# A change to a kernel

A Trainium2 kernel in raw Bass. Each change is traced through the code before it is run; then its result is given, and at the end why.

## The inputs

From the reference program:

~~~python
kernel_name = 'mk_vit_tower_cls_d1_tok_img256_r4_f965d7'
~~~

The reference program's inputs, by name, type and shape:

~~~text
x: float32 [32, 64, 64, 3]
cls_tok: float32 [1, 1, 64]
L0_tok_fc0_w: float32 [3, 32]
L0_tok_fc0_b: float32 [32]
L0_tok_sw0: float32 [32, 32, 20, 20]
L0_tok_cw0: float32 [32, 32]
L0_tok_cb0: float32 [32]
L0_tok_sw1: float32 [32, 32, 20, 20]
L0_tok_cw1: float32 [32, 32]
L0_tok_cb1: float32 [32]
L0_tok_sw2: float32 [32, 32, 20, 20]
L0_tok_cw2: float32 [32, 32]
L0_tok_cb2: float32 [32]
L0_tok_sw3: float32 [32, 32, 20, 20]
L0_tok_cw3: float32 [32, 32]
L0_tok_cb3: float32 [32]
L0_tok_fc1_w: float32 [32, 64]
L0_tok_fc1_b: float32 [64]
L0_tok_fc2_w: float32 [64, 1]
L0_tok_fc2_b: float32 [1]
L0_attn_w_qkv: float32 [64, 192]
L0_attn_b_qkv: float32 [192]
L0_attn_w_proj: float32 [64, 64]
L0_attn_b_proj: float32 [64]
L0_ffn_gate_w: float32 [64, 64]
L0_ffn_lattice_weights: float32 [64, 64, 64]
L0_ffn_out_w: float32 [64, 64]
L0_ffn_out_b: float32 [64]
L0_ffn_ln_g: float32 [64]
L0_ffn_ln_b: float32 [64]
~~~

## The kernel

This version passes the check below. Parts that the changes do not touch are left out, as marked.

~~~python
from contextlib import ExitStack
import concourse.bass as bass
from concourse import mybir
NIMG, GRID, CH, MODES, LAYERS = 32, 64, 32, 20, 4
FC = 64
RI = 2
B4 = 4
NG = 4
GIMG = B4 * NG
PASSES = NIMG // GIMG
PIX = GRID * GRID
BANK = 512
KYG = MODES // B4
KXD = MODES // B4
MIXB = KYG * KXD
KOUT = RI * MODES
Q = 32
OCT = 8
# ... lines 19 to 24 stand in the diff
SLOT = [0, 1, 2, 3, 4]
LAST = MODES - B4
SPARE = 3
PIXELS_IN_INVERSE = [[], [], [], [2], [3], [0, 1], [4, 5], [6, 7, 8, 9, 10, 11]]
PIXELS_AFTER = [[], [12], [], [], [13], [], [], [14], [], [], [15], [], [], [], [], []]
PIXEL_ORDER = [k for slot in PIXELS_IN_INVERSE + PIXELS_AFTER for k in slot]
def head_pair(k):
    return (2, 4, 6)[k % 3]
def head_banks(p):
    return 2 if p == PASSES - 1 else 1
def pair_of(k):
    return (0, 4, 6)[(k - 2) % 3]
def columns_done(k):
    return max(k, 1)
def pixels_done(k):
    return max(PIXEL_ORDER.index(i) for i in range(k + 1)) + 1
FB = 4
EXPAND_AT = 4
BIAS = CH
DH0 = CH + 1
EH0 = DH0 + KOUT
TABLE = EH0 + 4 * Q
ROWN = 64
TOK = GRID + 1
HEADS, HD = 8, 8
EXPERTS, TOPK = 64, 6
RADIUS = 32
EH = EXPERTS // 2
EPS = 1e-5
NT = NIMG * TOK
BC = 4
NC = NIMG // BC
CT = BC * TOK
NZ = 5
ZT = NT // NZ
VH = HD + 1
LW = EXPERTS + 2
SENTINEL = -3.0e38
LB = 8
LK = NIMG // LB
PAIRS = EXPERTS // 2
OUTPUT_AT = [84, 104, 136]
PROJECT_AT = [n + 2 * i for n in OUTPUT_AT for i in range(LB // BC)]
ADD_AT = [n + 2 for n in PROJECT_AT]
CENTRE_AT = [n + 6 for n in OUTPUT_AT]
FINISH_AT = [n + 12 for n in OUTPUT_AT]
ZR = 6
LN_STEP = 13
ROWS_AT, CHOICE_AT, PARTS_AT = 26, 32, 40
TAIL_STEPS = 52
CHOICE_PAIRS = [None] + [[first + s * span // 12 for s in range(13)] for first, span in ((0, 12), (13, 14), (28, 12))]
# ... lines 76 to 87 left out
class Count:
    def __init__(self, sem, per_turn, unit=1, credit=0):
        self.sem, self.stride, self.unit, self.credit = sem, per_turn * unit, unit, credit
class Steps:
    def __init__(self, eng):
        self.eng, self.turn = eng, 0
    def wait(self, count, done):
        value = self.turn * count.stride + done * count.unit + count.credit
        if value > 0:
            self.eng.wait_ge(count.sem, value)
    def next(self):
        self.turn += 1
def vit_kernel(nc, coords_w, coords_c, expand0, fc0_t, tables, spec_w, fc1_w, fc1_b, fc2_w, fc2_b,
# ... lines 101 to 104 left out
    with ctx:
        def sb(name, shape, dt=F32):
            return ctx.enter_context(nc.sbuf_tensor(name, shape, dt))
        def sem(name):
            return ctx.enter_context(nc.semaphore(name))
        X = sb("X", [128, NG, B4, 4, 4, GRID])
        XC = sb("XC", [128, GIMG, 2, GRID])
        WORK = sb("WORK", [128, 2 * 5120])
        SPEC = sb("SPEC", [128, KYG, MODES, RI * GIMG])
        SW = sb("SW", [128, RING, B4, MODES * CH])
        MIXED = sb("MIXED", [128, MIXB * 128])
        S0 = sb("S0", [128, NOCT * SPW])
        work, spec_mem = WORK[:], SPEC[:].rearrange("p a b c -> p (a b c)")
        pieces = [SW[:, i] for i in range(RING)]
        XPS = sb("XPS", [128, SPARE * 1024])
        pixel_homes = ([work[:, 8192:9216], work[:, 9216:10240]] + [XPS[:, 1024 * i:1024 * i + 1024] for i in range(SPARE)]
                       + [MIXED[:, 1024 * i:1024 * i + 1024] for i in range(3)]
                       + [work[:, 1024 * i:1024 * i + 1024] for i in range(6)] + [XPS[:, 0:1024], XPS[:, 1024:2048]])
        XP = [home.rearrange("p (h u c v) -> p h u c v", h=2, c=CH, v=2) for home in pixel_homes]
        Z = [work[:, at:at + 1024].rearrange("p (y c v) -> p y c v", c=CH, v=2) for at in (8192, 9216, 6144, 7168)]
        COORDS = work[:, 8192:10240].rearrange("p (s h u c v) -> p s h u c v", s=NOCT, h=2, c=CH, v=2)
        ZC = work[:, 0:2048].rearrange("p (s y c v) -> p s y c v", s=NOCT, c=CH, v=2)
        G = work[:, 0:8192].rearrange("p (s b h o v) -> p s b h o v", s=2, b=B4, o=CH, v=2)
        MODE = [m.rearrange("p (y k o) -> p y k o", y=2, o=2 * CH)
                for m in (work[:, 8192:8192 + 2 * MODES * CH], spec_mem[:, 0:2 * MODES * CH])]
        FH = work[:, 4096:8192].rearrange("p (r n) -> p r n", n=BANK)
        HO = work[:, 8192:10240].rearrange("p (a b) -> p a b", a=4)
        DW = sb("DW", [128, 2, 2 * Q])
        EW = sb("EW", [128, 2 * GRID])
        ident = sb("ident", [128, 128])
        TABLES = sb("TABLES", [128, LAYERS, TABLE])
        E0 = sb("E0", [128, OCT, 128])
        F0 = sb("F0", [CH, OCT, Q])
        W0 = sb("W0", [128, OCT, CH])
        W1 = sb("W1", [128, FC])
        B1 = sb("B1", [128, 1])
        W2 = sb("W2", [128, CH])
        B2 = sb("B2", [128, 1])
        WQKVZ, WP = sb("WQKV", [128, 5 * GRID]), sb("WP", [GRID, GRID])
        WQKV = WQKVZ[0:GRID]
        BQK, BV, BP = sb("BQK", [128, 2]), sb("BV", [TOK, GRID]), sb("BP", [TOK, GRID])
        GATE, WO, OB = sb("GATE", [GRID, EXPERTS]), sb("WO", [128, GRID]), sb("OB", [TOK, GRID])
        LNG, LNB = sb("LNG", [TOK, GRID]), sb("LNB", [TOK, GRID])
        HM = sb("HM", [128, HEADS // 2])
        OUTSIDE = sb("OUTSIDE", [TOK, TOK])
        BAND4 = sb("BAND4", [TOK, 4 * TOK])
        T1 = work[:, 0:5120].rearrange("p (s a b) -> p s a b", s=2, a=KOUT)
        TR = work[:, 5120:10240].rearrange("p (r a b c) -> p r a b c", r=2, a=B4, b=MODES)
        PSALL = ctx.enter_context(nc.psum_tensor("PSALL", [128, 8, BANK], F32))
        PS = [PSALL[:, i, :] for i in range(8)]
        spec_bank, mix_bank = PS[2:4], PS[6:8]
        first_consts, consts = sem("columns_dft_loaded"), sem("consts_loaded")
        psum_zeroed, ring_zeroed = sem("psum_zeroed"), sem("weights_ring_zeroed")
        NF = GIMG * FB // 2
        xp_ready, c_full = Count(sem("pixels_on_partitions"), GIMG), Count(sem("columns_full"), columns_done(GIMG - 1))
# ... lines 160 to 165 stand in the diff
        stored = [Count(sem(f"modes_stored{g}"), 1, unit=16) for g in range(NG)]
        straight_in = Count(sem("first_modes_copied"), 1, unit=16 * (KXD + 1))
        pool_straight_in = Count(sem("first_modes_copied_by_pool"), 1, unit=16 * (KXD - 1))
        loaded = [None] + [Count(sem(f"modes_loaded{g}"), 1, unit=32) for g in range(1, NG)]
        ih_full, g_ready = Count(sem("inverse_rows_full"), 2 * NG), Count(sem("inverse_rows_ready"), 4 * NG, credit=4)
        x_full, x_ready = Count(sem("x_full"), 4 * NG, credit=16), Count(sem("x_ready"), 4 * NG, credit=16)
        c0_full, z0_ready = Count(sem("coords_columns_full"), 1), Count(sem("coords_rows_on_partitions"), NOCT)
        s0_full, s0_ready = Count(sem("coords_spectrum_full"), 1), Count(sem("coords_spectrum_ready"), 1)
        w0_full, w0_ready = Count(sem("fc0_pointwise_full"), 1), Count(sem("fc0_pointwise_ready"), 1)
        xw_in, xc_in = Count(sem("coords_pixels_loaded"), 1, unit=16), Count(sem("coords_loaded"), 1, unit=16)
        fc1_full, fc1_ready = Count(sem("fc1_full"), NF), Count(sem("fc1_ready"), NF)
        fc2_full, fc2_ready = Count(sem("fc2_full"), GIMG), Count(sem("fc2_ready"), GIMG)
        ho_out = Count(sem("hidden_stored"), NG, unit=128)
        arena = X[:].rearrange("p g b q c w -> p (g b q c w)")
        H = arena[0:TOK, 0:2048].rearrange("p (b d) -> p b d", b=NIMG)
        Y = arena[0:TOK, 2048:6144].rearrange("p (b t d) -> p b t d", b=NIMG, t=2)
        TMP = arena[0:TOK, 6144:8192].rearrange("p (b d) -> p b d", b=NIMG)
        YT = arena[:, 8192:8192 + NT]
        QTW = arena[:, 10272:10272 + NT + 128]
        QT = QTW[:, 0:NT]
        KT = arena[:, 12352:12352 + NT]
        V = T1[0:TOK, 0].rearrange("p a b -> p (a b)")[:, 0:NIMG * HEADS * VH].rearrange("p (b h e) -> p b h e", b=NIMG, h=HEADS)
        VZ = T1[:, 0].rearrange("p a b -> p (a b)")
        O = T1[0:TOK, 1].rearrange("p a b -> p (a b)")[:, 0:2048].rearrange("p (b d) -> p b d", b=NIMG)
        modes_mem = TR.rearrange("p r a b c -> p (r a b c)")
        sw_mem = SW[:].rearrange("p a b c -> p (a b c)")
        KM = sw_mem[:, 8320:8320 + HEADS * CT].rearrange("p (r h t) -> p r h t", r=2, h=HEADS // 2)
        HT = HEADS * TOK
        PR = sw_mem[0:TOK, 0:4 * HT].rearrange("p (r h t) -> p r h t", r=4, h=HEADS)
        PTZ = sw_mem[:, 4 * HT:6 * HT].rearrange("p (r h t) -> p r h t", r=2, h=HEADS)
        PT = PTZ[0:TOK]
        NV = TMP
        OT = MIXED[0:GRID, 0:2 * CT].rearrange("p (r t) -> p r t", r=2)
        LG = arena[0:TOK, 14272:14272 + NIMG * LW].rearrange("p (b e) -> p b e", b=NIMG)
        LR = MIXED[0:TOK, 640:640 + NIMG * LW].rearrange("p (b e) -> p b e", b=NIMG)
        SC = XC[0:TOK].rearrange("p b c w -> p (b c w)").rearrange("p (b e) -> p b e", b=NIMG)
        SC3 = [m.rearrange("p (b g t e) -> p b g t e", b=LB, g=2, t=3)
               for m in (arena[0:TOK, 10272:10272 + LB * 6 * EH], arena[0:TOK, 12352:12352 + LB * 6 * EH])]
        F = SC
        ZX = modes_mem[:, NT:NT + ZR * ZT].rearrange("p (r t) -> p r t", r=ZR)
        LT = modes_mem[:, 0:NT]
        PARTS3 = sw_mem[:, 0:NT].bitcast(BF16).rearrange("p (g t) -> p g t", g=2)
        REST = sw_mem[:, 6 * HT + 1024:6 * HT + 1024 + 2 * NT].rearrange("p (g t) -> p g t", g=2)
        WE = spec_mem[:, 0:EXPERTS // 2 * GRID].rearrange("p (e d) -> p e d", d=GRID)
        SEL = sw_mem[:, 6 * HT:6 * HT + 1024].bitcast(BF16).rearrange("p (e n) -> p e n", n=128)
        SQ = T1[0:TOK].rearrange("p s a b -> p (s a b)")[:, 0:NIMG * GRID].rearrange("p (b d) -> p b d", b=NIMG)
        M8 = spec_mem[0:TOK, 2560:2560 + NIMG * 8].rearrange("p (b e) -> p b e", b=NIMG)
        smx = sb("smx", [TOK, NIMG, HEADS])
        emx = sb("emx", [TOK, NIMG, HEADS])
        rden = sb("rden", [TOK, NIMG, HEADS])
        st = sb("st", [TOK, 4, NIMG])
        h_in, last_h_in, tail_w = sem("tokens_loaded"), sem("last_tokens_loaded"), sem("tail_weights_loaded")
        middle_h_in, wide_zeroed = sem("middle_tokens_loaded"), sem("qkv_rows_zeroed")
        hidden_tokens = hid_scr.rearrange("p g b (h w) -> h (p g b) w", w=GRID)
        probs_zeroed = sem("lower_probabilities_zeroed")
        we_in, sel_ready, zeros_set = sem("expert_weights_loaded"), sem("selector_ready"), sem("part_zeros_set")
        nv_full, nv_ready, em_ready, nw_ready = sem("outside_full"), sem("outside_ready"), sem("exp_max_ready"), sem("outside_weighed")
        ones_set = sem("ones_set")
        high_ready, rest_ready, mid_ready, lo_ready = sem("high_ready"), sem("rest_ready"), sem("middle_ready"), sem("low_ready")
        dve_step = sem("dve_step")
        var_ready, dev_ready = sem("variance_ready"), sem("deviation_ready")
        centred, squared, y_ready = sem("centred"), sem("squared"), sem("layernorm_ready")
        hb_ready, hl_ready, ob_ready = sem("residual_and_bias_ready"), sem("residual_and_shift_ready"), sem("output_bias_ready")
        sum_ready, mean_ready, square_sum_ready = sem("sums_ready"), sem("means_ready"), sem("square_sums_ready")
        inverse_ready, half_ready = sem("inverse_deviations_ready"), sem("first_half_normalized")
        top_ready, weight_ready = sem("top_scores_ready"), sem("score_weights_ready")
        chosen, weighed, ln_ready, scaled = sem("chosen"), sem("chosen_weighed"), sem("last_layernorm_ready"), sem("last_scaled")
        yt_full, yt_ready = sem("yt_full"), sem("yt_ready")
        q_full, q_ready = sem("q_full"), sem("q_ready")
        k_full, k_ready = sem("k_full"), sem("k_ready")
        v_full, v_ready = sem("v_full"), sem("v_ready")
        km_ready, s_full, s_ready = sem("masked_keys_ready"), sem("scores_full"), sem("scores_ready")
        max_ready, sub_ready, exp_ready = sem("max_ready"), sem("shifted_ready"), sem("exp_ready")
        pt_full, pt_ready = sem("pt_full"), sem("pt_ready")
        o_full, o_ready = sem("o_full"), sem("o_ready")
        ot_full, ot_ready = sem("ot_full"), sem("ot_ready")
        pj_full, pj_ready = sem("projected_full"), sem("projected_ready")
        lg_full, lg_ready = sem("logits_full"), sem("logits_ready")
        le_ready, lx_ready, sc_ready = sem("shifted_logits_ready"), sem("exp_logits_ready"), sem("expert_scores_ready")
        st_full = sem("st_full")
        gt_full, gt_ready = sem("gate_rows_full"), sem("gate_rows_ready")
        bc_full, zx_ready, zx_used = sem("broadcast_full"), sem("zx_ready"), sem("zx_used")
        lt_full, lt_ready = sem("lt_full"), sem("lt_ready")
        f_full, f_ready = sem("ffn_full"), sem("ffn_ready")
# ... lines 250 to 255 stand in the diff
                          MIXED[NG * x:128:2 * NG, d * MODES * CH:(d + 1) * MODES * CH]
                          ).then_inc(count.sem, 16)
        def tail_sync(sp):
            sp.dma_start(H[1:TOK, NIMG - B4:], hidden_tokens[:, NIMG - B4:]).then_inc(last_h_in, 16)
            sp.dma_start(WE, w_expert).then_inc(we_in, 16)
            for k in range(LK):
                a = slice(k * LB, (k + 1) * LB)
                if k < LK - 1:
                    sp.wait_ge(out_ready, k + 1)
                else:
                    sp.wait_ge(last_ready, 1)
                sp.dma_start(out.rearrange("b t d -> t b d")[:, a], TMP[:, a]).then_inc(out_stored, 16)
            sp.wait_ge(out_stored, 16 * LK)
        def tail_tensor(pe):
            pe.wait_ge(tail_w, 16 * TAIL_LOADS)
            pe.wait_ge(wide_zeroed, 1)
            def transposes(c, src, width, dst, full):
                for i in range(BC):
                    m = pe.transpose(dst[0:width, i * TOK:(i + 1) * TOK], src(c * BC + i), ident[0:TOK, 0:TOK])
                m.then_inc(full, 1)
            def qkv(c):
                pe.wait_ge(yt_ready, c + 1)
                x = YT[:, c * CT:(c + 1) * CT]
                if c:
                    pe.wait_ge(q_ready, c)
                pe.matmul(PS[2][:, 0:CT], WQKVZ[:, 0:2 * GRID], x, start=True, stop=True).then_inc(q_full, 1)
                if c:
                    pe.wait_ge(k_ready, c)
                pe.matmul(PS[3][:, 0:CT], WQKVZ[:, 2 * GRID:4 * GRID], x, start=True, stop=True).then_inc(k_full, 1)
                if c:
                    pe.wait_ge(v_ready, c)
                for i in range(BC):
                    b = c * BC + i
                    m = pe.matmul(PS[4][0:TOK, i * GRID:(i + 1) * GRID], YT[0:GRID, b * TOK:(b + 1) * TOK],
                                  WQKV[:, 4 * GRID:5 * GRID], start=True, stop=True)
                m.then_inc(v_full, 1)
            def outside_sums(c):
                pe.wait_ge(v_ready, c + 1)
                if c >= 2:
                    pe.wait_ge(nv_ready, c - 1)
                pe.matmul(PS[5 + c % 2][0:TOK, 0:BC * GRID].rearrange("p (b h e) -> p b h e", b=BC, h=HEADS), OUTSIDE[:],
                          V[:, c * BC:(c + 1) * BC, :, 0:HD], start=True, stop=True).then_inc(nv_full, 1)
            for i in range(6):
                pe.matmul(PS[7], ident[:], TABLES[:, :, 0:128], start=True, stop=True)
            for c in range(NC + 2):
                if c < NC:
                    pe.wait_ge(y_ready, c * BC // LB + 1)
                    if c >= 2:
                        pe.wait_ge(yt_ready, c - 1)
                    transposes(c, lambda b: Y[:, b, 0, :], GRID, PS[c % 2], yt_full)
# ... lines 306 to 356 left out
            def gate_rows(c):
                if c == 0:
                    pe.wait_ge(pj_ready, (ROWS_AT - 5) // BC)
                elif c == 1:
                    pe.wait_ge(pj_ready, (ROWS_AT - 5) // BC + 1)
                elif c == 2:
# ... lines 363 to 458 left out
        def tail_scalar(act):
            act.wait_ge(tail_w, 16 * TAIL_LOADS)
            def feature_rows(c, rows, done):
                act.wait_ge(yt_full, done + c + 1)
                nc.scalar.copy(YT[0:rows, c * CT:(c + 1) * CT], PS[c % 2][0:rows, 0:CT]).then_inc(yt_ready, 1)
# ... lines 464 to 495 left out
            def gate_rows_out(c):
                act.wait_ge(gt_full, c + 1)
                nc.scalar.copy(YT[:, c * CT:(c + 1) * CT], (PS[7] if c < 2 else PS[0])[:, 0:CT]).then_inc(gt_ready, 1)
            def gate_logits_out(c):
# ... lines 500 to 502 left out
                nc.scalar.copy(LG[:, c * BC:(c + 1) * BC, 0:EXPERTS],
                               (PS[7] if c < 2 else PS[1])[0:TOK, 0:BC * EXPERTS].rearrange("p (b e) -> p b e", b=BC)).then_inc(lg_ready, 1)
            def high_part(c):
                t = slice(c * CT, (c + 1) * CT)
                act.wait_ge(st_full, c + 1)
                nc.scalar.copy(PARTS3[0:3 * EH, :, t], PSALL[0:3 * EH, 6:8, 0:CT]).then_inc(high_ready, 1)
            def middle_part(c):
                t = slice(c * CT, (c + 1) * CT)
                act.wait_ge(rest_ready, c + 1)
                nc.scalar.copy(PARTS3[0:2 * EH, :, t], REST[0:2 * EH, :, t]).then_inc(mid_ready, 1)
            for i in range(TAIL_STEPS):
# ... lines 514 to 525 left out
                if i >= LAG and i - LAG < NIMG:
# ... lines 527 to 530 left out
                    nc.scalar.copy(PT[:, b % 2].rearrange("p (a h) t -> p a (h t)", a=2), PTP[0:TOK]).then_inc(pt_ready, 1)
# ... lines 532 to 546 left out
            for z in range(NZ):
# ... lines 548 to 557 left out
                nc.scalar.copy(LT[:, z * ZT:(z + 1) * ZT], PS[4 + z % 2][:, 0:ZT]).then_inc(lt_ready, 1)
            deviation(2, LK - 1)
        def outside_sums_out(act, c):
            act.wait_ge(nv_full, c + 1)
            nc.scalar.copy(NV[:, c * BC:(c + 1) * BC, :], PS[5 + c % 2][0:TOK, 0:BC * GRID].rearrange("p (b d) -> p b d", b=BC)
                           ).then_inc(nv_ready, 1)
        def turn_out(act, c):
            act.wait_ge(ot_full, c + 1)
            nc.scalar.copy(OT[:, c % 2, :], PS[7][0:GRID, 0:CT]).then_inc(ot_ready, 1)
# ... lines 567 to 672 left out
        def tail_vector(dve):
# ... lines 674 to 700 left out
            def in_head(m):
                if m in (9, 10):
                    if m == 9:
                        dve.wait_ge(fc1_full.sem, fc1_full.stride + GIMG)
# ... lines 705 to 870 left out
        def _(sp):
# ... lines 872 to 881 left out
            turn, passes = Steps(sp), Steps(sp)
# ... lines 883 to 897 left out
            def layer(p, l):
# ... lines 899 to 905 left out
                for n in range(1, NG):
                    sp.dma_start(spec_scr[n].rearrange("x j m -> j x m"),
                                 MIXED[n:128:NG].rearrange("j (x m) -> j x m", x=KXD)).then_inc(stored[n].sem, 16)
                for n in range(1, NG):
# ... lines 910 to 917 left out
            for p in range(PASSES):
                for l in range(LAYERS):
# ... lines 920 to 923 left out
                    turn.next()
                    if l + 1 < LAYERS or p + 1 < PASSES:
                        load_pieces((l + 1) % LAYERS)
                for n in range(NG):
                    if p == PASSES - 1 and n == 1:
                        sp.wait_ge(ho_out.sem, ho_out.stride)
                        sp.dma_start(H[0:1], cls_rows).then_inc(h_in, 16)
                        sp.dma_start(H[1:TOK, 0:GIMG], hidden_tokens[:, 0:GIMG]).then_inc(h_in, 16)
                    if p == PASSES - 1 and n == NG - 1:
                        sp.wait_ge(ho_out.sem, ho_out.stride + 128 * n)
                        sp.dma_start(H[1:TOK, GIMG:NIMG - B4], hidden_tokens[:, GIMG:NIMG - B4]).then_inc(middle_h_in, 16)
                    passes.wait(fc2_ready, B4 * (n + 1))
# ... lines 936 to 940 left out
                passes.next()
            sp.wait_ge(ho_out.sem, PASSES * NG * 128)
            tail_sync(sp)
        @block.tensor
        def _(pe):
# ... lines 946 to 948 left out
            pe.wait_ge(first_consts, 32)
            pe.wait_ge(consts, 16 * CONST_LOADS)
            turn, cols, passes, firsts = Steps(pe), Steps(pe), Steps(pe), Steps(pe)
            def dft_columns(banks, pixels):
                for i in range(2):
                    for h in range(2):
                        for j in range(2):
                            for p in range(4):
                                m = pe.matmul(banks[p][64 * j:64 * j + 64, 256 * i:256 * i + 256], DW[Q * p:Q * p + Q, h, :],
                                              pixels[i][Q * p:Q * p + Q, h, 4 * j:4 * j + 4].rearrange("p u c v -> p c u v"),
                                              start=(h == 0), stop=(h == 1), skip_group_check=True, tile_position=(Q * p, 64 * j))
                return m
            def two_columns():
                cols.wait(xp_ready, pixels_done(1))
                dft_columns(PS[4:8], XP[0:2]).then_inc(c_full.sem, 1)
            def columns(s):
                if s < GIMG:
                    cols.wait(xp_ready, pixels_done(s))
                    if s == 2:
                        turn.wait(x_ready, -1)
                    else:
                        cols.wait(z_ready, max(s - 2, 2))
                if s > 2:
                    cols.wait(half_full, s - 2)
                for h in range(2):
                    for j in range(2):
                        for image, p in ((s, 0), (s, 2), (s - 1, 1), (s - 1, 3)):
                            if 2 <= image < GIMG:
                                m = pe.matmul(PS[pair_of(image) + p // 2][64 * j:64 * j + 64, p % 2 * 256:p % 2 * 256 + 256],
                                              DW[Q * p:Q * p + Q, h, :],
                                              XP[image][Q * p:Q * p + Q, h, 4 * j:4 * j + 4].rearrange("p u c v -> p c u v"),
                                              start=(h == 0), stop=(h == 1), skip_group_check=True, tile_position=(Q * p, 64 * j))
                                if image == s:
                                    first = m
                if s < GIMG:
                    first.then_inc(half_full.sem, 1)
                if s > 2:
                    m.then_inc(c_full.sem, 1)
            def dft_rows(l, bank, at, z):
                for kyg in range(KYG):
                    for y in range(2):
                        m = pe.matmul(bank[64 * y:64 * y + 64, at + kyg * KOUT:at + kyg * KOUT + ROWN],
                                      z[:, 2 * kyg + y].rearrange("p c v -> p (c v)"), TABLES[:, l, DH0:DH0 + ROWN],
                                      start=True, stop=True, skip_group_check=True, tile_position=(0, 64 * y))
                return m
            def rows(l, k):
                r = k // 2
                cols.wait(z_ready, k + 1)
                if k % 2 == 0:
                    if r < 2:
                        turn.wait(x_ready, 0)
                    else:
                        turn.wait(sp_ready, r - 1)
# ... lines 1002 to 1012 stand in the diff
            def first_pointwise(bank):
                for i in range(OCT):
                    for p in range(4):
                        m = pe.matmul(PS[bank][Q * p:Q * p + Q, i * CH:(i + 1) * CH], F0[:, i, :], TABLES[0:CH, 0, 0:CH],
                                      start=True, stop=True, tile_position=(0, Q * p))
                m.then_inc(w0_full.sem, 1)
            def first_rows(s, bank):
                firsts.wait(z0_ready, s + 1)
                m = dft_rows(0, PS[bank], s * SPW, ZC[:, s])
                if s == NOCT - 1:
                    m.then_inc(s0_full.sem, 1)
            def first_expand(r, banks):
                if r == 0:
                    firsts.wait(s0_ready, 1)
                    firsts.wait(w0_ready, 1)
                if banks is spec_bank:
                    if r >= 2:
                        turn.wait(sp_ready, r - 1)
                elif r:
                    turn.wait(sp_ready, r)
                for i in range(2 * r, 2 * r + 2):
                    m = pe.matmul(banks[r % 2][:, i % 2 * SPW:(i % 2 + 1) * SPW], E0[:, i % OCT, :],
                                  S0[:, i // OCT * SPW:(i // OCT + 1) * SPW], start=True, stop=True)
                m.then_inc(sp_full.sem, 1)
                if r == ROUNDS - 1:
                    firsts.next()
            def mix():
                for blk in range(MIXB):
                    kxd, kyg, job = blk // KYG, blk % KYG, blk // 4
                    if blk == 0:
                        turn.wait(sp_ready, ROUNDS)
                    if kyg == 0:
                        turn.wait(piece_in[SLOT[kxd]], SLOT[:kxd + 1].count(SLOT[kxd]))
                    if blk % 4 == 0 and job >= 2:
                        turn.wait(mix_ready, job - 1)
                    for q in range(B4):
                        c = (4 * kyg + q) * CH
                        m = pe.matmul(mix_bank[job % 2][32 * q:32 * q + RI * GIMG, (blk % 4) * 128:(blk % 4 + 1) * 128],
                                      SPEC[:, kyg, 4 * kxd + q, :], pieces[SLOT[kxd]][:, :, c:c + CH],
                                      start=True, stop=True, tile_position=(0, 32 * q))
                    if kyg == KYG - 1:
                        m.then_inc(piece_used.sem, 1)
                    if blk % 4 == 3 or blk == MIXB - 1:
                        if kyg == KYG - 1:
                            m = pe.matmul(mix_bank[job % 2][32 * q:32 * q + RI * GIMG, (blk % 4) * 128:(blk % 4 + 1) * 128],
                                          SPEC[:, kyg, 4 * kxd + q, :], pieces[SLOT[kxd]][:, :, c:c + CH],
                                          start=True, stop=True, tile_position=(0, 32 * q))
                        m.then_inc(mix_full.sem, 1)
            def inverse_rows(l, n, y):
                if n == 0 and y == 0:
# ... lines 1063 to 1065 left out
                elif y == 0:
# ... lines 1067 to 1069 left out
                for a, b in ((0, 8), (8, MODES // 2)):
# ... lines 1071 to 1077 left out
            def pointwise(l, n, t):
                for half in range(2):
                    if n or t:
                        turn.wait(x_ready, 2 * (2 * n + t) - 1 + half)
                    elif l == 0:
                        passes.wait(xc_in, 1)
# ... lines 1084 to 1125 left out
            def layer(p, l):
                if l:
                    forward(l)
                    cols.next()
# ... lines 1130 to 1133 left out
                for n in range(NG):
                    for t in range(SETS):
                        if n == NG - 1 and t and l < LAYERS - 1:
                            two_columns()
                        if n == NG - 1 and t and l == LAYERS - 1 and p + 1 < PASSES:
# ... lines 1139 to 1145 left out
                        if n + 1 < NG:
                            inverse_rows(l, n + 1, t)
            def head_first(p, tiles):
                for j in range(2):
                    for image, d in tiles:
                        if image < GIMG:
                            m = pe.matmul(PS[head_pair(2 * image + d // 2) + d % 2][FC * j:FC * (j + 1), :], W1[Q * d:Q * d + Q, :],
                                          X[Q * d:Q * d + Q, image // B4, image % B4, 2 * j:2 * j + 2].rearrange("p q c w -> p (q c w)"),
                                          start=True, stop=True, tile_position=(Q * d, FC * j))
                            if j and d % 2:
                                m.then_inc(fc1_full.sem, 1)
            first_columns_dft()
            first_pointwise(3)
            for s in range(NOCT):
                first_rows(s, 2)
            for r in range(ROUNDS):
                first_expand(r, spec_bank)
            for p in range(PASSES):
                layer(p, 0)
                turn.next()
                for l in range(1, LAYERS):
                    layer(p, l)
                    turn.next()
                turn.wait(x_ready, 0)
                turn.wait(g_ready, 0)
                head_first(p, [(0, 0), (0, 1)])
                for m0 in range(GIMG + 1):
                    if m0:
                        passes.wait(fc1_ready, 2 * m0)
                    if m0 < GIMG:
                        if m0 == 0 and p + 1 < PASSES:
                            firsts.wait(z0_ready, NOCT)
                        head_first(p, [(m0, 2), (m0 + 1, 0), (m0, 3), (m0 + 1, 1)])
                    if m0:
                        banks = head_banks(p)
                        if m0 > banks:
                            passes.wait(fc2_ready, m0 - banks)
                        for i in range(FB):
                            m = pe.matmul(PS[(m0 - 1) % banks][32 * i:32 * i + 32, :], W2[:], FH[:, (m0 - 1) % 2 * FB + i, :],
                                          start=True, stop=True, tile_position=(0, 32 * i))
                        m.then_inc(fc2_full.sem, 1)
                    if p + 1 < PASSES:
                        if m0 == 0:
                            first_pointwise(1)
                        if m0 in (1, 2):
                            if m0 == 1:
                                firsts.wait(w0_ready, 1)
                            first_rows(m0 - 1, 1)
                        if EXPAND_AT <= m0 < EXPAND_AT + ROUNDS:
                            first_expand(m0 - EXPAND_AT, [PS[1], PS[1]])
                passes.wait(fc2_ready, GIMG)
                passes.next()
            tail_tensor(pe)
# ... lines 1199 to 1211 stand in the diff
                    w = min(BANK, MIXB * 128 - j * BANK)
                    nc.scalar.copy(MIXED[:, j * BANK:j * BANK + w].rearrange("p (n o v) -> p n v o", o=CH, v=2),
                                   mix_bank[j % 2][:, 0:w].rearrange("p (n v o) -> p n v o", o=CH, v=2)).then_inc(mix_ready.sem, 1)
                turn.wait(mix_ready, N_MIX)
                if l == 0 and p:
                    act.wait_ge(ho_out.sem, p * ho_out.stride)
                straight(act, KXD - 1, 0, straight_in)
            def activated(l, n, t, p):
                turn.wait(x_full, 4 * n + 2 * t + p + 1)
                nc.scalar.activation(
                    X[:, n].rearrange("p b (z d) c w -> p d z b (c w)", z=2)[:, p, :, :, 2 * t * GRID:2 * (t + 1) * GRID],
                    PSALL[:, 2 * p:2 * p + 2, :].rearrange("p z (b n) -> p z b n", b=B4),
                    ACT.Gelu, bias=TABLES[:, l, BIAS:BIAS + 1]).then_inc(x_ready.sem, 1)
            def first_spectrum(bank):
                firsts.wait(s0_full, 1)
                nc.scalar.copy(S0[:], PS[bank][:, 0:NOCT * SPW]).then_inc(s0_ready.sem, 1)
# ... lines 1228 to 1235 stand in the diff
                        for d in range(2):
                            activated(l, n, t, d)
            first_spectrum(2)
            for r in range(ROUNDS):
                spectrum(r, spec_bank)
            for p in range(PASSES):
                for l in range(LAYERS):
                    layer(p, l)
                    turn.next()
                for m in range(GIMG):
                    for e in range(2):
                        k = 2 * m + e
                        passes.wait(fc1_full, k + 1)
                        if m >= 2 and e == 0:
                            passes.wait(fc2_full, m - 1)
                        s = k % 4 * 2
                        nc.scalar.activation(FH[:, s:s + 2, :], PSALL[:, head_pair(k):head_pair(k) + 2, :], ACT.Gelu, bias=B1[:, 0:1]
                                             ).then_inc(fc1_ready.sem, 1)
                    if p + 1 < PASSES:
                        if m == 2:
                            first_spectrum(1)
                        if EXPAND_AT <= m < EXPAND_AT + ROUNDS:
                            spectrum(m - EXPAND_AT, [PS[1], PS[1]])
                passes.next()
            tail_scalar(act)
        @block.vector
        def _(dve):
            for i in range(8):
                z = nc.vector.memset(PS[i], 0.0)
            z.then_inc(psum_zeroed, 1)
            dve.sem_inc(g_ready.sem, g_ready.credit)
            dve.wait_ge(first_consts, 32)
            turn, cols, passes, firsts = Steps(dve), Steps(dve), Steps(dve), Steps(dve)
            def pixels_onto_partitions(k):
                n, b = k // B4, k % B4
                if k < 12:
                    turn.wait(x_ready, 4 * (n + 1))
                    if k == 0:
                        turn.wait(ih_full, 6)
                    if k == 5:
                        turn.wait(straight_in, 1)
                        turn.wait(pool_straight_in, 1)
                        for g in range(1, NG):
                            turn.wait(stored[g], 1)
                    if k == 8:
                        turn.wait(x_full, 12)
                else:
                    turn.wait(x_ready, 4 * (n + 1) - 4 * NG)
                    if k == 12:
                        turn.wait(x_full, 0)
                    if k >= 14:
                        cols.wait(c_full, columns_done(k - 12))
                nc.vector.transpose(XP[k].rearrange("p h u c v -> p (h u) v c"),
                                    X[:, n, b].rearrange("p q c (h w) -> p h (q c) w", h=2)).then_inc(xp_ready.sem, 1)
            def rows_onto_partitions(z, bank, b):
                return nc.vector.transpose(
                    z.rearrange("p y c v -> p c y v"),
                    PSALL[:, bank:bank + 4, 256 * b:256 * b + 256].rearrange("p k (c g) -> p c k g", c=CH))
            def image_rows_onto_partitions(z, bank):
                return nc.vector.transpose(
                    z.rearrange("p y c v -> p c y v"),
                    PSALL[:, bank:bank + 2, :].rearrange("p b (k c g) -> p c (b k) g", k=2, c=CH))
            def first_rows_onto_partitions():
                firsts.wait(c0_full, 1)
                for s in range(NOCT):
                    rows_onto_partitions(ZC[:, s], 4, s).then_inc(z0_ready.sem, 1)
            def first_weights(bank):
                firsts.wait(w0_full, 1)
                nc.vector.tensor_copy(W0[:].rearrange("p a b -> p (a b)"), PS[bank][:, 0:OCT * CH]).then_inc(w0_ready.sem, 1)
                firsts.next()
            def inverse_rows_out(n, y, x):
                if x == 0:
                    turn.wait(ih_full, 2 * n + y + 1)
                    if n >= 2 and y == 0:
                        turn.wait(x_full, 4 * (n - 1))
                nc.vector.transpose(G[:, n % 2, 2 * x + y].rearrange("p h o v -> p o h v"),
                                    PSALL[:, 4 + 2 * x:6 + 2 * x, :].rearrange("p k (h o v) -> p (k h) o v", o=CH, v=2)
                                    .rearrange("p h o v -> p o h v")
                                    ).then_inc(g_ready.sem, 1)
            def layer(l):
                if l:
                    for k in range(GIMG):
                        cols.wait(c_full, columns_done(k))
                        if k < 2:
                            rows_onto_partitions(Z[k], 4, k).then_inc(z_ready.sem, 1)
                        else:
                            if k >= 4:
                                turn.wait(sp_full, (k - 4) // 2 + 1)
# ... lines 1324 to 1329 stand in the diff
                            inverse_rows_out(n, y, x)
                        if l + 1 < LAYERS:
                            for k in PIXELS_IN_INVERSE[2 * n + y]:
                                pixels_onto_partitions(k)
            in_head, tail = tail_vector(dve)
            first_rows_onto_partitions()
            first_weights(3)
            for p in range(PASSES):
                layer(0)
                turn.next()
                for l in range(1, LAYERS):
                    layer(l)
                    turn.next()
                    cols.next()
                if p + 1 < PASSES:
                    first_rows_onto_partitions()
                for m in range(GIMG):
                    if m % 4 == 0 and m:
                        passes.wait(ho_out, m // 4)
                    if m == 0 and p + 1 < PASSES:
                        first_weights(1)
                    if p == PASSES - 1:
                        in_head(m)
                    passes.wait(fc2_full, m + 1)
                    nc.vector.tensor_scalar(HO[:, m % 4, :], PS[m % head_banks(p)], B2[:, 0:1], None, ALU.add
                                            ).then_inc(fc2_ready.sem, 1)
                if p + 1 < PASSES:
                    passes.wait(ho_out, NG)
                passes.next()
            tail()
        @block.gpsimd
        def _(pool):
            nc.gpsimd.memset(WQKVZ[GRID:128], 0.0).then_inc(wide_zeroed, 1)
            pool.wait_ge(wide_zeroed, 1)
            nc.gpsimd.memset(SW[:], 0.0).then_inc(ring_zeroed, 1)
            pool.wait_ge(ring_zeroed, 1)
            for dst, src in [(WQKVZ[0:GRID], w_qkv), (BQK, b_qk), (BV, b_v), (WP, w_proj), (BP, b_proj), (GATE, gate_w),
                             (WO, out_w), (OB, out_b), (LNG, ln_g), (LNB, ln_b), (HM, head_mask),
                             (OUTSIDE, outside), (BAND4, band4)]:
                pool.dma_start(dst[:], src).then_inc(tail_w, 16)
            turn = Steps(pool)
            for p in range(PASSES):
                for l in range(LAYERS):
                    if l == 0 and p:
                        pool.wait_ge(ho_out.sem, p * ho_out.stride)
                    for d in range(KXD - 1):
                        turn.wait(mix_ready, -(-(d + 1) * KYG // 4))
                        straight(pool, d, 1, pool_straight_in)
                    turn.next()
            tail_pool(pool)
def row_of(layer, p, q, c):
    return 16 * p + 4 * q + c if layer % 2 else 4 * p + 16 * q + c
def constants():
    import numpy as np
    w = np.arange(GRID)
    k = np.arange(MODES)
# ... lines 1386 to 1388 left out
    dft_w = np.zeros((4, Q, 2, RI, Q))
    for h in range(2):
        dft_w[:, :, h, 0, 0:MODES], dft_w[:, :, h, 1, 0:MODES] = cos[Q * h:Q * h + Q], -sin[Q * h:Q * h + Q]
    dft_h = np.zeros((RI, GRID, MODES, RI))
    dft_h[0, :, :, 0], dft_h[1, :, :, 0] = cos, sin
    dft_h[0, :, :, 1], dft_h[1, :, :, 1] = -sin, cos
    idft_h = np.zeros((MODES, RI, GRID, RI))
# ... lines 1396 to 1398 left out
    idft_w = np.zeros((2, RI, Q, 2, GRID))
    for c in range(2):
        idft_w[c, 0, 0:MODES, c], idft_w[c, 1, 0:MODES, c] = twice * cos.T, -twice * sin.T
# ... lines 1402 to 1418 left out
def layout(inputs):
# ... lines 1420 to 1426 left out
    xc = xa.reshape(PASSES, GIMG, 4, 4, 4, SETS, 2, GRID)
    xa = xa.reshape(PASSES, NOCT, OCT, 4, 4, 4, 2, 2, 2, Q)
    d["coords_w"] = xa.transpose(0, 5, 9, 1, 8, 4, 6, 2, 3, 7).reshape(PASSES, 128, NOCT * 1024)
    d["coords_c"] = xc.transpose(0, 4, 3, 5, 2, 1, 6, 7).reshape(PASSES, 128, GIMG * 128)
# ... lines 1431 to 1447 left out
    d["spec_w"] = sw.transpose(0, 3, 6, 1, 5, 4, 2).reshape(LAYERS, KXD, B4, CH, MODES * CH)
# ... lines 1449 to 1469 left out
def program(nc, arrays):
    args = [nc.dram_tensor(f"in_{n}", arrays[n].shape, F32, kind="ExternalInput").ap() for n in INS]
    args.append(nc.dram_tensor("spec_scr", (NG, KXD, B4 * RI * B4, MODES * CH), F32).ap())
    args.append(nc.dram_tensor("hid_scr", (PASSES, NG, B4, PIX), F32).ap())
# ... lines 1474 to 1483 left out
~~~

## The check

Each version is built for the chip and then run in the instruction-level simulator with its race detector on. The run must end, and the outputs must be finite and agree with the reference within bounds. A version can fail by a data race, a semaphore race, a deadlock, NaN or inf, wrong values, a read of memory that it has not written, or a refusal by the build. The simulator fills memory that was never written with NaN and refuses most reads of bytes that still belong to an earlier tile.

## Change 1, to the kernel above

~~~diff
--- before.py
+++ after.py
@@ -19,6 +19,7 @@
 NOCT = GIMG // OCT
 ROUNDS = GIMG // 2
 SPW = KYG * KOUT
+FIRST_PART = 3 * MODES
 N_MIX = (MIXB + 3) // 4
 SETS = 2
 RING = 5
@@ -160,6 +161,8 @@
         half_full = Count(sem("first_half_columns_full"), GIMG - 2)
         z_ready = Count(sem("rows_on_partitions"), GIMG)
         sp_full, sp_ready = Count(sem("sp_full"), ROUNDS), Count(sem("sp_ready"), ROUNDS)
+        first_full = Count(sem("last_pair_first_image_full"), 1)
+        part_ready = Count(sem("last_image_first_part_ready"), 1)
         mix_full, mix_ready = Count(sem("mix_full"), N_MIX), Count(sem("mix_ready"), N_MIX)
         piece_used = Count(sem("weights_piece_used"), KYG, credit=KYG - 1)
         piece_in = [Count(sem(f"weights_piece_loaded{i}"), SLOT.count(i), unit=64) for i in range(RING)]
@@ -250,6 +253,8 @@
         out_ready, last_ready, out_stored = sem("out_ready"), sem("last_chunk_ready"), sem("out_stored")
         SPR = [PSALL[:, 2 * i:2 * i + 2, 0:4 * TOK] for i in range(2)]
         PTP = PSALL[:, 4:6, 0:4 * TOK]
+        def last_image(y):
+            return SPEC[:].rearrange("p k m (r y x n) -> p n x y (k m) r", r=RI, x=2, n=NG)[:, NG - 1, 1, y]
         def straight(eng, d, x, count):
             at = 64 * x + RI * B4 * d
             eng.dma_start(MODE[0][at:at + RI * B4].rearrange("p y k o -> p y (k o)"),
@@ -1002,11 +1007,14 @@
                 m = dft_rows(l, spec_bank[r % 2], k % 2 * SPW, Z[k % 4])
                 if k % 2:
                     m.then_inc(sp_full.sem, 1)
+                elif k == GIMG - 2:
+                    m.then_inc(first_full.sem, 1)
             def forward(l):
                 for s in range(2, GIMG + 1):
                     columns(s)
                     rows(l, s - 2)
                 rows(l, GIMG - 1)
+                cols.wait(part_ready, 1)
             def first_columns_dft():
                 firsts.wait(xw_in, 1)
                 dft_columns(PS[4:8], [COORDS[:, i] for i in range(NOCT)]).then_inc(c0_full.sem, 1)
@@ -1199,13 +1207,19 @@
         @block.scalar
         def _(act):
             act.sem_inc(x_ready.sem, x_ready.credit)
-            turn, passes, firsts = Steps(act), Steps(act), Steps(act)
+            turn, cols, passes, firsts = Steps(act), Steps(act), Steps(act), Steps(act)
             def spectrum(r, banks):
                 turn.wait(sp_full, r + 1)
                 nc.scalar.copy(
                     SPEC[:].rearrange("p k m (r y x n) -> p n x y (k m) r", r=RI, x=2, n=NG)[:, r // 2, r % 2],
                     banks[r % 2][:, 0:2 * SPW].rearrange("p (b n r) -> p b n r", b=2, r=RI)
                 ).then_inc(sp_ready.sem, 1)
+            def last_spectrum():
+                cols.wait(first_full, 1)
+                nc.scalar.copy(last_image(0), PS[3][:, 0:SPW].rearrange("p (n r) -> p n r", r=RI))
+                turn.wait(sp_full, ROUNDS)
+                nc.scalar.copy(last_image(1)[:, FIRST_PART:], PS[3][:, SPW:2 * SPW].rearrange("p (n r) -> p n r", r=RI)[:, FIRST_PART:]
+                               ).then_inc(sp_ready.sem, 1)
             def mixed(p, l):
                 for j in range(N_MIX):
                     turn.wait(mix_full, j + 1)
@@ -1228,8 +1242,10 @@
                 firsts.next()
             def layer(p, l):
                 if l:
-                    for r in range(ROUNDS):
+                    for r in range(ROUNDS - 1):
                         spectrum(r, spec_bank)
+                    last_spectrum()
+                    cols.next()
                 mixed(p, l)
                 for n in range(NG):
                     for t in range(SETS):
@@ -1324,6 +1340,10 @@
                             image_rows_onto_partitions(Z[k % 4], pair_of(k)).then_inc(z_ready.sem, 1)
                         for i in PIXELS_AFTER[k]:
                             pixels_onto_partitions(i)
+                    turn.wait(sp_full, ROUNDS)
+                    nc.vector.tensor_copy(last_image(1)[:, 0:FIRST_PART],
+                                          PS[3][:, SPW:2 * SPW].rearrange("p (n r) -> p n r", r=RI)[:, 0:FIRST_PART]
+                                          ).then_inc(part_ready.sem, 1)
                 for n in range(NG):
                     for y in range(2):
                         for x in range(2):
~~~

### Trace

1. The hunks in order.
   - `FIRST_PART = 3 * MODES` is 60.
   - Two Counts, `first_full` and `part_ready`, each take one increment per turn.
   - `last_image(y)` is a view of SPEC for n = 3, x = 1.
   - `rows` gains an increment at k = 14.
   - `forward` ends with `cols.wait(part_ready, 1)`.
   - ScalarE gains `cols` and `last_spectrum`, which reads PS[3] and writes SPEC.
   - ScalarE's `layer` runs seven rounds of `spectrum`, then `last_spectrum()` and `cols.next()`.
   - VectorE gains a wait on `sp_full` and a `tensor_copy` from PS[3] into SPEC.

2. Shapes. SPW = 5·40 = 200 and SPEC is [128, 5, 20, 32]. In `last_image`, `(r y x n)` gives 2·2·2·4 = 32, and indexing n = 3, x = 1, y leaves [128, 100, 2]. The source `PS[3][:, 0:SPW]` becomes [128, 100, 2]. The split at 60 gives 60 and 40 rows on both sides. For r = 7 the old copy indexed `[:, r // 2, r % 2]` = (3, 1), the same place, with b mapped to y. The values agree.

3. Are all the source bytes final when read? `dft_rows` writes ROWN = 64 columns every 40. Image 14 (at = 0) writes 0:64, 40:104, 80:144, 120:184 and 160:224, so it spills into 200:224. Image 15 (at = 200) starts at 200 and ends at 424, under 512. It overwrites the spill and never touches 0:200. The Trainium skill's PSUM page says that `first_mm` clears bits, not data, so columns 0:200 keep image 14's values. The bytes are disjoint.

4. Operand legality. VectorE and ScalarE may read PSUM and write SBUF. `tensor_copy` has one PSUM input, all fp32. The destination step is 32 elements for the mode and 8 for r, with partitions in dim 0. Nothing is refused here.

5. Counts of `sp_ready`. Layers with l > 0 give 7 from `spectrum` plus 1 from `last_spectrum`, so 8 = ROUNDS. Layer 0 gives 8 through the startup or head calls. `turn.wait(sp_ready, ROUNDS)` in `mix` still matches.

6. Counts of the new semaphores. ScalarE's `cols` advances once for each l > 0, and TensorE's `cols.next()` stands after `forward(l)`. On the first use, turn 0, the waited value is 1. On the second it is 1 + 1 = 2, and over two passes the last is 6. `first_full` is raised once per `forward`, at k = 14. `part_ready` is raised once inside VectorE's `if l:`. One engine increments each, so no foreign increment can satisfy a wait.

7. Deadlock? For k = 14, r = 7, `rows` waits for `sp_ready` 6, which rounds 0 to 5 give. Rows 14 raises `first_full`. Rows 15 needs `z_ready` 16; VectorE's k = 15 branch waits for `sp_full` (15−4)//2+1 = 6, already given by rows 11. Rows 15 then raises `sp_full` to 8. Both copy engines proceed, `part_ready` rises, and TensorE goes on. No cycle appears among the printed waits.

8. Reuse of SPEC. TensorE's mix reads begin after `part_ready` and after `sp_ready` 8. The first ScalarE copy in `last_spectrum` has no increment of its own, but the second copy on the same strict FIFO carries one. VectorE's write follows `c_full` of this layer, and TensorE issued the previous inverse reads of MODE[1] before those columns. VectorE's and ScalarE's destinations are different bytes: ScalarE takes y = 0 everywhere and y = 1 from 60, VectorE takes y = 1 below 60. The SBUF side is ordered.

9. Reuse of PS[3] afterwards. TensorE passes `part_ready` and, in mix, `sp_ready` 8 before any later write to that bank. Both readers are done by then.

10. What happens on PS[3] between rows 14 and rows 15? `spec_bank[7 % 2]` is PS[3] for both images. After rows 14, `m.then_inc(first_full.sem, 1)` lets ScalarE run `nc.scalar.copy(last_image(0), PS[3][:, 0:SPW]...)`. TensorE's next work is `rows(l, GIMG - 1)`, whose one wait for k = 15 is `cols.wait(z_ready, k + 1)`; the `if k % 2 == 0` waits are skipped. `z_ready` comes from VectorE's transpose of image 15 and says nothing of ScalarE. So a TensorE write at 200:424 and a ScalarE read at 0:200 use one bank, on all quadrants, with no ordering either way.

11. Does timing keep them apart? The transpose of image 15 covers 1024 elements per partition, longer than a ScalarE copy of 200 elements, so rows 15 often starts later. ScalarE may still be finishing `spectrum(6)`, though, and no semaphore makes the gap certain. The old code avoided the question: ScalarE read the bank only after `sp_full`, that is, after both images.

12. The second meeting on PS[3]. VectorE waits on `turn.wait(sp_full, ROUNDS)` and ScalarE on `turn.wait(sp_full, ROUNDS)`. The same increment, the last matmul of rows 15, releases both. VectorE reads PS[3] columns 200:320 and ScalarE 320:400, on all 128 partitions. VectorE's transpose of image 15 is finished, since rows 15 needed it, and `PIXELS_AFTER[15]` is empty, so VectorE is free. ScalarE is free too unless its first copy is late. The reads start almost together. The PSUM page counts ScalarE-read with VectorE-read on one bank and quadrant as a collision even at disjoint columns, and says colliding readers mostly get wrong data.

13. Could anything stagger these reads? `part_ready` is waited on only by TensorE, and `sp_ready` is not waited on by VectorE here. No line orders the two copies. This happens in every layer l > 0.

14. Weighing. Shapes, values, counts, SPEC ordering and liveness hold. The remaining faults are bank faults on PS[3]: the unordered TensorE write beside ScalarE's early read, first in program order but dependent on timing, and the paired reads, near certain to overlap. No byte is shared, so a checker working only on bytes would let both through. The chip's rule is by bank and quadrant, and the check counts bank conflicts as races. The forecast is a data race through a PSUM bank conflict on PS[3], with a pass possible if the detector looks only at bytes.

Verdict before the run: it fails with a data race (chance of passing: 40 in 100).

### Result

The version failed with a data race.

~~~text
PsumBankConflict: PSUM bank conflict (core 0): PE WRITE(PSALL) and the earlier Activation READ(PSALL) both use PSUM bank 3, partitions 0-31, and nothing orders them: the earlier instruction is Activation instruction #41 and engine PE is only synchronized with Activation instructions through #39.
Prior Instruction I-10903 : ACT TensorCopy wait:S[last_pair_first_image_full]>=1 out=[dt.float32@SPEC_set+7:[[3200, 128], [16, 200]]] in=[dt.float32@PSALL_set+1536:[[4096, 128], [1, 200]]] 
Current Instruction I-1748 :  PE Matmult wait:S[rows_on_partitions]>=16 out=[dt.float32@PSALL_set+1736:[[4096, 64], [1, 64]]] in=[dt.float32@TABLES_set+234:[[804, 128], [1, 64]], dt.float32@WORK_set+7168:[[10240, 128], [1, 64]]] start_tensor_calc=True stop_tensor_calc=True tile_size=(128, 64) tile_position=(0, 0) 
~~~

## Trying a fix

Step 10 found it: the PE write at PSALL+1736 is image 15's rows, the Activation read at +1536 is `last_image(0)`, both bank 3. Step 12's paired reads need curing too. Separate banks supply both: PS[0] and PS[1], drained of image 14, keep the early copy and the split.

~~~diff
--- before.py
+++ after.py
@@ -990,8 +990,9 @@
                 if s > 2:
                     m.then_inc(c_full.sem, 1)
-            def dft_rows(l, bank, at, z):
+            def dft_rows(l, bank, at, z, rest=None):
                 for kyg in range(KYG):
+                    dst = rest if rest is not None and kyg * MODES >= FIRST_PART else bank
                     for y in range(2):
-                        m = pe.matmul(bank[64 * y:64 * y + 64, at + kyg * KOUT:at + kyg * KOUT + ROWN],
+                        m = pe.matmul(dst[64 * y:64 * y + 64, at + kyg * KOUT:at + kyg * KOUT + ROWN],
                                       z[:, 2 * kyg + y].rearrange("p c v -> p (c v)"), TABLES[:, l, DH0:DH0 + ROWN],
                                       start=True, stop=True, skip_group_check=True, tile_position=(0, 64 * y))
@@ -1005,5 +1006,8 @@
                     else:
                         turn.wait(sp_ready, r - 1)
-                m = dft_rows(l, spec_bank[r % 2], k % 2 * SPW, Z[k % 4])
+                if k == GIMG - 1:
+                    m = dft_rows(l, PS[0], 0, Z[k % 4], PS[1])
+                else:
+                    m = dft_rows(l, spec_bank[r % 2], k % 2 * SPW, Z[k % 4])
                 if k % 2:
                     m.then_inc(sp_full.sem, 1)
@@ -1219,5 +1223,5 @@
                 nc.scalar.copy(last_image(0), PS[3][:, 0:SPW].rearrange("p (n r) -> p n r", r=RI))
                 turn.wait(sp_full, ROUNDS)
-                nc.scalar.copy(last_image(1)[:, FIRST_PART:], PS[3][:, SPW:2 * SPW].rearrange("p (n r) -> p n r", r=RI)[:, FIRST_PART:]
+                nc.scalar.copy(last_image(1)[:, FIRST_PART:], PS[1][:, 0:SPW].rearrange("p (n r) -> p n r", r=RI)[:, FIRST_PART:]
                                ).then_inc(sp_ready.sem, 1)
             def mixed(p, l):
@@ -1343,5 +1347,5 @@
                     turn.wait(sp_full, ROUNDS)
                     nc.vector.tensor_copy(last_image(1)[:, 0:FIRST_PART],
-                                          PS[3][:, SPW:2 * SPW].rearrange("p (n r) -> p n r", r=RI)[:, 0:FIRST_PART]
+                                          PS[0][:, 0:SPW].rearrange("p (n r) -> p n r", r=RI)[:, 0:FIRST_PART]
                                           ).then_inc(part_ready.sem, 1)
                 for n in range(NG):
~~~

Image 14 stays in bank 3. Image 15 fills PS[0] columns 0:144 for VectorE and PS[1] 120:224 for ScalarE, covering reads 0:120 and 120:200. `z_ready` 16 follows the transpose that drained image 14 from banks 0 and 1; `part_ready` and `sp_ready` 8 guard the mix and later reuse. No count changes. The remaining risk is an access in a left-out line, most likely between `forward` and `mix`; it seems small. Chance of passing: 88 in 100.

The patched version passed the check.

The run confirms that the patched version passes the check; it was not run on a chip. The patch cures both bank conflicts: three banks now hold what bank 3 held, and neither a wait nor a count was added. The early copy and the split between ScalarE and VectorE stay, at the price of two more banks in use. The forecast guessed at left-out lines between `forward` and `mix`. No hunk was tested alone.

## Why change 1 failed

The deciding rule, from the Trainium skill's PSUM page, goes by bank and 32-partition quadrant, so disjoint columns do not help. Before the change ScalarE alone evacuated the bank, and only after `sp_full`, raised once both images were written. A chip would be harmed when the accesses overlap: the page reports `PSUM_COLLISION` and mostly wrong data for colliding reads. Whether they overlap here was not run.

The trace in hindsight. The forecast was right, and step 10 decided it. One detail of step 4 is false: in `(r y x n)` the step for r is 16 elements, and 8 is the step for y; the message prints the copy's output as `[16, 200]`. Its conclusion that nothing is refused stands.

Deciding steps 10 and 12 hold against the code, as do the extents 0:200 and 200:424 of step 3 and the six turns of step 6. Step 8's claim about reads of MODE[1] rests on left-out lines. The doubt in step 14 about a checker working only on bytes is settled: the detector goes by bank and partitions.

The second fault, in step 12, was not reported by a run. The patched version lacks it: ScalarE's last copy reads PS[1] and VectorE's reads PS[0].

To carry over. When a change lets an engine read part of a PSUM bank earlier, or splits one bank's evacuation between ScalarE and VectorE, list every other engine's access to that bank and quadrant and find the semaphore ordering each pair; disjoint columns do not suffice.
